# A change to a kernel

A Trainium2 kernel in Tile for eight cores. Each change is traced through the code before it is run; then its result is given, and at the end why.

## The inputs

From the reference program:

~~~python
kernel_name = 'mk_xattn_ffn_d1_seqx_r4_f3a2e8'
~~~

The reference program's inputs, by name, type and shape, before any split over the cores:

~~~text
x: bfloat16 [8, 256, 256]
ctx_1024: bfloat16 [8, 256, 256]
mask_Bx1x1xS2_fk0: bfloat16 [8, 1, 1, 256]
L0_xattn_Wq: bfloat16 [256, 256]
L0_xattn_bq: bfloat16 [256]
L0_xattn_Wk: bfloat16 [256, 256]
L0_xattn_bk: bfloat16 [256]
L0_xattn_Wv: bfloat16 [256, 256]
L0_xattn_bv: bfloat16 [256]
L0_xattn_Wo: bfloat16 [256, 256]
L0_xattn_bo: bfloat16 [256]
L0_ffn_w_gate: bfloat16 [256, 8]
L0_ffn_c_fc: bfloat16 [8, 256, 768]
L0_ffn_c_proj: bfloat16 [8, 384, 256]
~~~

## The kernel

This version passes the check below.

~~~python
from contextlib import ExitStack
import numpy as np
import concourse.bass as bass
import concourse.tile as tile
from concourse import mybir
F32 = mybir.dt.float32
BF16 = mybir.dt.bfloat16
AF = mybir.ActivationFunctionType
OP = mybir.AluOpType
AX = mybir.AxisListType
SHARD = ("core_a", "core_b", "hbm")
GROUPS = [list(range(8))]
H, DH, D, S, E, FF = 16, 16, 256, 256, 8, 384
CAP = 1024.0
OKW = 2048.0
ALL_OK = 256 * (H * OKW + 2)
def input_shard_spec():
    return {
        "x": (SHARD, None, None),
        "ctx_1024": (SHARD, None, None),
        "mask_Bx1x1xS2_fk0": (SHARD, None, None, None),
    }
def kernel(tc, ins, outs):
    nc = tc.nc
    out = outs[0]
    x_d = ins["x"][0].rearrange("(t p) d -> p t d", p=128)
    c_d = ins["ctx_1024"][0].rearrange("(t p) d -> p t d", p=128)
    m_d = ins["mask_Bx1x1xS2_fk0"][0, 0]
    low_d = nc.inline_tensor(np.tril(np.ones((8, 8), np.float32), -1), name="low")
    ET = mybir.EngineType
    with (
        tc.sbuf_pool(name="w", bufs=1) as wp,
        tc.sbuf_pool(name="s", bufs=1) as sp,
        tc.sbuf_pool(name="r", bufs=3) as rp,
        tc.psum_pool(name="ps", bufs=3) as ps,
        ExitStack() as ctx,
        tc.manual_schedule(engines={ET.PE, ET.Activation, ET.DVE, ET.Pool}),
    ):
        big = tc.psum_pool(name="big", bufs=2)
        pb = big.__enter__()
        x_sb = [sp.tile([128, D], BF16, name=f"x_sb{t}") for t in range(2)]
        c_sb = [sp.tile([128, D], BF16, name=f"c_sb{t}") for t in range(2)]
        nc.sync.dma_start(out=x_sb[0][:], in_=x_d[:, 0, :])
        nc.scalar.dma_start(out=c_sb[0][:], in_=c_d[:, 0, :])
        W = {}
        def loadw(n):
            t = wp.tile([128, 2, D], BF16, name=n)
            nc.sync.dma_start(out=t[:], in_=ins["L0_xattn_" + n].rearrange("(k p) n -> p k n", p=128))
            W[n] = t
        def loadb(n):
            t = wp.tile([128, 2], BF16, name=n)
            nc.sync.dma_start(out=t[:], in_=ins["L0_xattn_" + n].rearrange("(k p) -> p k", p=128))
            W[n] = t
        def loadr(n):
            t = wp.tile([128, D], BF16, name=n)
            nc.sync.dma_start(out=t[:], in_=ins["L0_xattn_" + n].rearrange("(o n) -> o n", o=1).broadcast_to([128, D]))
            W[n] = t
        loadw("Wk")
        loadw("Wq")
        loadb("bk")
        loadr("bq")
        nc.sync.dma_start(out=c_sb[1][:], in_=c_d[:, 1, :])
        nc.sync.dma_start(out=x_sb[1][:], in_=x_d[:, 1, :])
        mkb = wp.tile([128, 2], BF16, name="mkb")
        nc.sync.dma_start(out=mkb[:], in_=m_d.rearrange("o (k p) -> p (o k)", p=128))
        loadw("Wv")
        loadr("bv")
        wo = wp.tile([128, 2, D], BF16, name="wo")
        for m in range(2):
            nc.sync.dma_start(out=wo[64 * m : 64 * m + 64], in_=ins["L0_xattn_Wo"][128 * m : 128 * m + 128, :].rearrange("(g q) n -> q g n", g=2))
        W["bo"] = wp.tile([128, D], BF16, name="bo")
        nc.gpsimd.memset(W["bo"][:], 0.0)
        nc.sync.dma_start(out=W["bo"][0:1, :], in_=ins["L0_xattn_bo"].rearrange("(o n) -> o n", o=1))
        wg = wp.tile([128, 2, E], BF16, name="wg")
        nc.sync.dma_start(out=wg[:], in_=ins["L0_ffn_w_gate"].rearrange("(k p) n -> p k n", p=128))
        fc, pj = [], []
        for e in range(E):
            t = wp.tile([128, 2, 2 * FF], BF16, name=f"fc{e}")
            nc.sync.dma_start(out=t[:], in_=ins["L0_ffn_c_fc"][e].rearrange("(k p) n -> p k n", p=128))
            fc.append(t)
            t = wp.tile([128, 3, D], BF16, name=f"pj{e}")
            nc.sync.dma_start(out=t[:], in_=ins["L0_ffn_c_proj"][e].rearrange("(k p) n -> p k n", p=128))
            pj.append(t)
        ones = wp.tile([128, 256], BF16, name="ones")
        nc.vector.memset(ones[:], 1.0)
        scr = {}
        def pace(n, cols=256):
            if "t" not in scr:
                scr["t"] = ps.tile([128, 256], F32, name="scr", tag="scr", bufs=1)
            for _ in range(n):
                nc.tensor.matmul(scr["t"][:, 0:cols], ones[:, 0:128], ones[:, 0:cols])
        pace(20, 128)
        warm = sp.tile([128, 1], F32, name="warm")
        nc.vector.memset(warm[:], 0.0)
        nc.scalar.activation(warm[:], warm[:], AF.Exp)
        ident = wp.tile([128, 128], BF16, name="ident")
        nc.gpsimd.memset(ident[:], 0.0)
        nc.gpsimd.affine_select(out=ident[:], in_=ident[:], compare_op=OP.not_equal, fill=1.0, base=0,
                                pattern=[[-1, 128]], channel_multiplier=1)
        eps = wp.tile([128, 1], F32, name="eps")
        nc.vector.memset(eps[:], 1e-5)
        mhalf = wp.tile([128, 1], F32, name="mhalf")
        nc.gpsimd.memset(mhalf[:], -0.5)
        eo = wp.tile([128, 2], F32, name="eo_sb")
        nc.vector.memset(eo[:, 0:1], 0.0)
        for r in range(4):
            nc.vector.memset(eo[32 * r : 32 * r + 16, 0:1], 1.0)
        nc.vector.tensor_scalar(eo[:, 1:2], eo[:, 0:1], -1.0, 1.0, OP.mult, OP.add)
        ebase = wp.tile([128, E], F32, name="ebase")
        nc.vector.memset(ebase[:], float(np.e))
        stx = [sp.tile([128, 9], F32, name=f"stx{i}") for i in range(3)]
        for i in range(3):
            nc.vector.memset(stx[i][:], 0.0)
            nc.vector.memset(stx[i][:, 8:9], D * 1e-5)
        va = sp.tile([128, 2, H, DH + 1], BF16, name="va")
        nc.vector.memset(va[:], 1.0)
        mvx = [sp.tile([128, 2], F32, name=f"mvx{i}") for i in range(3)]
        rsx = [sp.tile([128, 1], F32, name=f"rsx{i}") for i in range(3)]
        def ln_rs(i):
            nc.vector.bn_aggr(mvx[i][:], stx[i][:])
            nc.gpsimd.tensor_tensor(rsx[i][:], mvx[i][:, 1:2], mhalf[:], OP.pow)
        def center(dst, src, i):
            nc.vector.tensor_scalar(dst, src, mvx[i][:, 0:1], None, OP.subtract)
        def diag(i):
            dg = sp.tile([128, 128], BF16, name=f"dg{i}")
            nc.vector.tensor_scalar(dg[:], ident[:], rsx[i][:], None, OP.mult)
            return dg
        def ln_stats(src):
            st = rp.tile([128, nc.vector.BN_STATS_DIM], F32, name="st", tag="st", bufs=4)
            mv = rp.tile([128, 2], F32, name="mv", tag="mv", bufs=4)
            rs = rp.tile([128, 1], F32, name="rs", tag="rs", bufs=4)
            nc.vector.bn_stats(st[:], src)
            nc.vector.bn_aggr(mv[:], st[:])
            nc.vector.tensor_scalar(rs[:], mv[:, 1:2], 1e-5, None, OP.add)
            nc.gpsimd.tensor_tensor(rs[:], rs[:], mhalf[:], OP.pow)
            return mv, rs
        def ln_apply(dst, src, mv, rs):
            nc.vector.tensor_scalar(dst, src, mv[:, 0:1], rs[:], OP.subtract, OP.mult)
        def transp(src):
            tp = ps.tile([128, 2, 128], BF16, name="tp", tag="sm")
            for k in range(2):
                nc.tensor.transpose(tp[:, k, :], src[:, k * 128 : (k + 1) * 128], ident[:])
            return tp
        nc.vector.bn_stats(stx[0][:, 0:6], x_sb[0][:])
        ln_rs(0)
        xn = sp.tile([128, 2, D], BF16, name="xn")
        center(xn[:, 0, :], x_sb[0][:], 0)
        cT = [sp.tile([128, 2, 128], BF16, name=f"cT{c}") for c in range(2)]
        def ctransp(c):
            cT_ps = pb.tile([128, 2, 1024], BF16, name="cT_ps", tag="big")
            for k in range(2):
                nc.tensor.transpose(cT_ps[:, 0, k * 128 : (k + 1) * 128], c_sb[c][:, k * 128 : (k + 1) * 128], ident[:])
            nc.scalar.copy(cT[c][:].rearrange("p k n -> p (k n)"), cT_ps[:, 0, 0:256])
        ctransp(0)
        pace(2, 128)
        tp = pb.tile([128, 2, 1024], BF16, name="tp0", tag="big")
        for k in range(2):
            nc.tensor.transpose(tp[:, 0, k * 128 : (k + 1) * 128], xn[:, 0, k * 128 : (k + 1) * 128], ident[:])
        dg = diag(0)
        ds = sp.tile([128, 128], BF16, name="ds")
        dgl = sp.tile([128, 128], BF16, name="dgl")
        kz = [sp.tile([128, 2, S], BF16, name=f"kz{m}") for m in range(2)]
        bkf = sp.tile([128, 2], F32, name="bkf")
        bke = sp.tile([128, 2], F32, name="bke")
        mk = sp.tile([128, 2], F32, name="mk")
        nc.gpsimd.tensor_copy(bkf[:], W["bk"][:])
        nc.gpsimd.tensor_scalar(bke[:], eo[:], bkf[:, 1:2], None, OP.mult)
        nc.gpsimd.tensor_scalar(mk[:], mkb[:], -1e9, None, OP.mult)
        def kevac(c, m):
            cs = slice(c * 128, (c + 1) * 128)
            nc.vector.scalar_tensor_tensor(kz[m][:, :, cs], k_ps[(c, m)].unsqueeze(1).broadcast_to([128, 2, 128]), bkf[:, m : m + 1],
                                           eo[:].unsqueeze(2).broadcast_to([128, 2, 128]), OP.add, OP.mult)
        xnT = [sp.tile([128, 2, 128], BF16, name=f"xnT{t}") for t in range(2)]
        qT = [sp.tile([128, 2, 128], BF16, name=f"qT{t}") for t in range(2)]
        def qproj(q_ps, t, m):
            for k in range(2):
                nc.tensor.matmul(q_ps[m], W["Wq"][:, k, m * 128 : (m + 1) * 128], xnT[t][:, k, :], start=(k == 0), stop=False)
        def qbias(q_ps, by, m):
            nc.tensor.matmul(q_ps[m], W["bq"][:, m * 128 : (m + 1) * 128], by[:], start=False, stop=True)
        k_ps = {}
        def kproj(c):
            for m in range(2):
                k_ps[(c, m)] = ps.tile([128, 128], F32, name="k_ps", tag="sm")[:]
            for k in range(2):
                for m in range(2):
                    nc.tensor.matmul(k_ps[(c, m)], W["Wk"][:, k, m * 128 : (m + 1) * 128], cT[c][:, k, :], start=(k == 0), stop=(k == 1))
        nc.vector.tensor_copy(xnT[0][:].rearrange("p k n -> p (k n)"), tp[:, 0, 0:256])
        nc.vector.scalar_tensor_tensor(dgl[:], ident[:], rsx[0][:], dg[:], OP.mult, OP.subtract)
        nc.vector.tensor_scalar(ds[:], ident[:], rsx[0][:], mvx[0][:, 1:2], OP.mult, OP.mult)
        kproj(0)
        qb = pb.tile([128, 2, 512], F32, name="q_ps", tag="big")
        q_ps = [qb[:, m, 0:128] for m in range(2)]
        qproj(q_ps, 0, 0)
        rsb_sb = sp.tile([128, 128], F32, name="rsb_sb")
        rsb = ps.tile([128, 128], F32, name="rsb", tag="sm")
        nc.tensor.matmul(rsb[:], ones[:, 0:128], dg[:], start=True, stop=False)
        nc.tensor.matmul(rsb[:], ones[:, 0:128], dgl[:], start=False, stop=True)
        qproj(q_ps, 0, 1)
        kevac(0, 0)
        for pr in range(2):
            nc.scalar.activation(kz[1][:, pr, 0:128], k_ps[(0, 1)], AF.Identity, bias=bke[:, pr : pr + 1], scale=eo[:, pr : pr + 1])
            if pr == 0:
                nc.scalar.copy(rsb_sb[:], rsb[:])
        for m in range(2):
            qbias(q_ps, ds, m)
        for m in range(2):
            nc.vector.tensor_tensor(qT[0][:, m, :], q_ps[m], rsb_sb[:], OP.mult)
        ctransp(1)
        nc.vector.bn_stats(stx[1][:, 0:6], x_sb[1][:])
        ln_rs(1)
        pt = {}
        def logits(t, g, k):
            lg = pb.tile([128, 2, 4, 128], F32, name="lg", tag="big")
            for j in range(4):
                for rr in range(2):
                    r = 2 * g + rr
                    m, pr = j // 2, j % 2
                    sl = slice(32 * r, 32 * r + 32)
                    nc.tensor.matmul(lg[:, rr, j, :], kz[m][sl, pr, k * 128 : (k + 1) * 128], qT[t][sl, m, :], tile_position=(32 * r, 0))
            p = rp.tile([128, 2, 4, 128], BF16, name="p", tag="p", bufs=5)
            nc.scalar.activation(p[:], lg[:], AF.Exp, bias=mk[:, k : k + 1], scale=0.25)
            pt[(t, g, k)] = p
        v_ps = {}
        def vproj(t):
            v_ps[t] = ps.tile([128, D], F32, name="v_ps", tag="sm")
            for k in range(2):
                nc.tensor.matmul(v_ps[t][:], cT[t][:, k, :], W["Wv"][:, k, :], start=(k == 0), stop=(k == 1))
        def vevac(t):
            nc.vector.tensor_tensor(va[:, t, :, 0:DH], v_ps[t][:].rearrange("p (h d) -> p h d", h=H),
                                    W["bv"][:].rearrange("p (h d) -> p h d", h=H), OP.add)
        o_t, rc, at, w_t = {}, {}, {}, {}
        x2 = [sp.tile([128, D], F32, name=f"x2_{t}") for t in range(2)]
        x2n = [sp.tile([128, D], BF16, name=f"x2n{t}") for t in range(2)]
        hT = [sp.tile([128, 2, 128], BF16, name=f"hT{t}") for t in range(2)]
        atT = [sp.tile([128, 2, 128], BF16, name=f"atT{t}") for t in range(2)]
        selok = [sp.tile([128, E + H], BF16, name=f"selok{t}") for t in range(2)]
        sel = [selok[t][:, 0:E] for t in range(2)]
        wt = [sp.tile([128, E], F32, name=f"wt{t}") for t in range(2)]
        def av(t, g, k):
            if k == 0:
                o_t[(t, g)] = ps.tile([128, 8, DH + 1], F32, name="o_ps", tag="sm")
            if g == 0 and k == 0:
                rc[t] = sp.tile([128, H, 1], F32, name=f"rc{t}")
                at[t] = sp.tile([128, H, DH], BF16, name=f"at{t}")
            for rr in range(2):
                for j in range(4):
                    m, pr = j // 2, j % 2
                    h = 8 * m + 2 * (2 * g + rr) + pr
                    nc.tensor.matmul(o_t[(t, g)][:, 4 * m + 2 * rr + pr, :], pt[(t, g, k)][:, rr, j, :], va[:, k, h, :],
                                     start=(k == 0 and rr == 0 and j == 0), stop=(k == 1 and rr == 1 and j == 3))
        def norm(t, g):
            hs_ = slice(8 * g, 8 * g + 8)
            o_ps = o_t[(t, g)]
            nc.vector.reciprocal(rc[t][:, hs_, :], o_ps[:, :, DH : DH + 1])
            nc.vector.tensor_tensor(at[t][:, hs_, :], o_ps[:, :, 0:DH], rc[t][:, hs_, :].broadcast_to([128, 8, DH]), OP.mult)
        def at_transp_pe(t, g):
            tpa[(t, g)] = ps.tile([128, 128], BF16, name="tpa", tag="sm")
            nc.tensor.transpose(tpa[(t, g)][:], at[t][:, 8 * g : 8 * g + 8, :].rearrange("p h d -> p (h d)"), ident[:])
        def at_evac(t, g):
            nc.vector.tensor_copy(atT[t][:, g, :], tpa[(t, g)][:])
        def at_transp(t, g):
            at_transp_pe(t, g)
            at_evac(t, g)
        tpa = {}
        def resid(t):
            w_t[t] = ps.tile([128, D], F32, name="w_ps", tag="sm")
            nc.tensor.matmul(w_t[t][:], ident[:], x_sb[t][:], start=True, stop=False)
            nc.tensor.matmul(w_t[t][:], ones[:, 0:128], W["bo"][:], start=False, stop=False)
        def oproj(t, g):
            nc.tensor.matmul(w_t[t][:], atT[t][:, g, :], wo[:, g, :], start=False, stop=(g == 1))
        def okay(t):
            okt = sp.tile([128, H], F32, name=f"okt{t}")
            rcf = rc[t][:].rearrange("p h o -> p (h o)")
            nc.gpsimd.tensor_scalar(okt[:], rcf, 1e-30, OKW, OP.is_ge, OP.mult)
            nc.gpsimd.tensor_scalar(rcf, rcf, 1e30, None, OP.is_le)
            nc.gpsimd.tensor_tensor(selok[t][:, E : E + H], okt[:], rcf, OP.mult)
        gx = {}
        def gate_pe(t):
            g_ps = ps.tile([128, E], F32, name="g_ps", tag="sm")
            for k in range(2):
                nc.tensor.matmul(g_ps[:], hT[t][:, k, :], wg[:, k, :], start=(k == 0), stop=(k == 1))
            gl = sp.tile([128, E], F32, name=f"gl{t}")
            nc.scalar.copy(gl[:], g_ps[:])
            gx[t] = gl
        def gate1(t):
            gl = gx[t]
            top = sp.tile([128, 8], F32, name=f"top{t}")
            ex = sp.tile([128, E], F32, name=f"ex{t}")
            nc.vector.max(top[:], gl[:])
            nc.gpsimd.tensor_scalar(sel[t], gl[:], top[:, 1:2], None, OP.is_ge)
            nc.gpsimd.tensor_scalar(ex[:], gl[:], top[:, 0:1], None, OP.subtract)
            nc.gpsimd.tensor_tensor(ex[:], ebase[:], ex[:], OP.pow)
            gx[t] = ex
        sms = [sp.tile([128, 1], F32, name=f"sm{t}") for t in range(2)]
        def gate2(t, i):
            ex = gx[t]
            if i == 0:
                nc.vector.reduce_sum(sms[t][:], ex[:], axis=AX.X)
            elif i == 1:
                nc.vector.reciprocal(sms[t][:], sms[t][:])
            else:
                nc.vector.scalar_tensor_tensor(wt[t][:], ex[:], sms[t][:], sel[t], OP.mult, OP.mult)
        hps, hs, acc = {}, {}, {}
        def up(t, e, cut=False):
            parts = [(0, 2), (2, 3), (3, 5), (5, 6)] if cut else [(0, 3), (3, 6)]
            sl = rp.tile([128, 384], BF16, name="sl", tag="sl", bufs=3)
            hp = []
            for lo, hi in parts:
                bank = ph.tile([128, 384], F32, name="hp", tag="hp")
                for j in range(lo, hi):
                    for k in range(2):
                        nc.tensor.matmul(bank[:, (j - lo) * 128 : (j - lo + 1) * 128], fc[e][:, k, j * 128 : (j + 1) * 128], hT[t][:, k, :],
                                         start=(k == 0), stop=(k == 1))
                if hi <= 3:
                    nc.scalar.activation(sl[:, lo * 128 : hi * 128], bank[:, 0 : (hi - lo) * 128], AF.Silu)
                else:
                    hp.append((bank, lo - 3, hi - 3))
            hps[(t, e)] = (hp, sl)
        def glu(t, e):
            hp, sl = hps.pop((t, e))
            hs[(t, e)] = []
            for bank, lo, hi in hp:
                n = (hi - lo) * 128
                hh = rp.tile([128, n], BF16, name="hh", tag=f"hh{n}", bufs=7)
                nc.vector.tensor_tensor(hh[:], bank[:, 0:n], sl[:, lo * 128 : hi * 128], OP.mult)
                hs[(t, e)] += [hh[:, j * 128 : (j + 1) * 128] for j in range(hi - lo)]
        res = [sp.tile([128, D], BF16, name=f"res{t}") for t in range(2)]
        every = [sp.tile([128, 8, D], BF16, name=f"every{t}") for t in range(2)]
        yps = {}
        def down_pe(t, e):
            hh = hs[(t, e)]
            yp = ps.tile([128, D], F32, name="yp", tag="sm")
            for j in range(3):
                nc.tensor.matmul(yp[:], hh[j], pj[e][:, j, :], start=(j == 0), stop=(j == 2))
            yps[(t, e)] = yp
        def accum(t, e):
            src = acc.get(t, x2[t])
            dst = res[t] if e == E - 1 else rp.tile([128, D], F32, name="acc", tag="acc", bufs=3)
            nc.vector.scalar_tensor_tensor(dst[:], yps[(t, e)][:], wt[t][:, e : e + 1], src[:], OP.mult, OP.add)
            acc[t] = dst
        def down(t, e):
            down_pe(t, e)
            accum(t, e)
        cm = sp.tile([1, E + H], F32, name="cm")
        cbad = sp.tile([1, 2], F32, name="cbad")
        call = sp.tile([1, 8, E], F32, name="call")
        cmine = sp.tile([1, E], F32, name="cmine")
        ctree = sp.tile([1, 4, E], F32, name="ctree")
        flag = sp.tile([1, 1], mybir.dt.int32, name="flag")
        def guard_counts():
            c_ps = ps.tile([1, E + H], F32, name="c_ps", tag="sm")
            for t in range(2):
                nc.tensor.matmul(c_ps[:], ones[:, 0:1], selok[t][:], start=(t == 0), stop=(t == 1))
            nc.scalar.activation(cm[:], c_ps[:], AF.Copy, accum_out=cbad[:, 0:1])
            nc.gpsimd.tensor_scalar(cbad[:, 1:2], cbad[:, 0:1], ALL_OK, -2 * CAP, OP.is_equal, OP.mult)
            nc.gpsimd.tensor_scalar(cmine[:], cm[:, 0:E], cbad[:, 1:2], 2 * CAP, OP.add, OP.add)
        def guard_flag():
            nc.gpsimd.tensor_tensor(ctree[:], call[:, 0:4], call[:, 4:8], OP.add)
            nc.gpsimd.tensor_tensor(ctree[:, 0:2], ctree[:, 0:2], ctree[:, 2:4], OP.add)
            nc.gpsimd.tensor_tensor(ctree[:, 0], ctree[:, 0], ctree[:, 1], OP.add)
            nc.gpsimd.tensor_scalar(ctree[:, 1], ctree[:, 0], CAP, None, OP.is_gt)
            nc.gpsimd.tensor_tensor(ctree[:, 1, 0:4], ctree[:, 1, 0:4], ctree[:, 1, 4:8], OP.add)
            nc.gpsimd.tensor_tensor(ctree[:, 1, 0:2], ctree[:, 1, 0:2], ctree[:, 1, 2:4], OP.add)
            nc.gpsimd.tensor_tensor(ctree[:, 1, 0:1], ctree[:, 1, 0:1], ctree[:, 1, 1:2], OP.add)
            nc.gpsimd.tensor_copy(flag[:], ctree[:, 1, 0:1])
        def send(t, pieces, guard=False):
            n = 128 // pieces
            sls = [slice(i * n, (i + 1) * n) for i in range(pieces)]
            with tc.collective(replica_groups=GROUPS, shared_outs=[every[t][:]] + ([call[:]] if guard else []), sems=pieces + guard) as cc:
                if guard:
                    g_inc = cc.remote_dma_broadcast_einops(call[:], cmine[:], remote_sem=cc.sems[pieces], repeat="R p f -> S p R f")
                incs = [cc.remote_dma_broadcast_einops(every[t][s_], res[t][s_], remote_sem=r_, repeat="R p f -> S p R f")
                        for s_, r_ in zip(sls, cc.sems)]
                for s_, r_, i_ in zip(sls, cc.sems, incs):
                    cc.wait_inc(r_, i_, acquire=[every[t][s_]])
                if guard:
                    cc.wait_inc(cc.sems[pieces], g_inc, acquire=[call[:]])
            for q, s_ in enumerate(sls):
                (nc.scalar if q % 2 else nc.sync).dma_start(out=out.rearrange("r (t p) d -> p t r d", p=128)[s_, t], in_=every[t][s_])
        def slow():
            cum = wp.tile([128, 128], BF16, name="cum")
            nc.gpsimd.affine_select(out=cum[:], in_=ones[:, 0:128], compare_op=OP.is_gt, fill=0.0, base=0,
                                    pattern=[[1, 128]], channel_multiplier=-1)
            mrow_b = sp.tile([128, S], BF16, name="mrow_b")
            nc.sync.dma_start(out=mrow_b[:], in_=m_d.broadcast_to([128, S]))
            mrow = sp.tile([128, S], F32, name="mrow")
            nc.gpsimd.tensor_scalar(mrow[:], mrow_b[:], -1e9, None, OP.mult)
            low = wp.tile([128, 8], F32, name="low_sb")
            nc.sync.dma_start(out=low[:], in_=low_d[bass.ds(nc.sync.partition_id(), 1), :].broadcast_to([128, 8]))
            for t in range(2):
                for g in range(2):
                    for i in range(8):
                        m, r, pr = i // 4, 2 * g + (i // 2) % 2, i % 2
                        h = 8 * m + 2 * r + pr
                        sl = slice(32 * r, 32 * r + 32)
                        lg = ph.tile([128, S], F32, name="lg", tag="hp")
                        nc.tensor.matmul(lg[:], qT[t][sl, m, :], kz[m][sl, pr, :], tile_position=(32 * r, 0))
                        sc = rp.tile([128, S], F32, name="sc", tag="sc")
                        nc.vector.scalar_tensor_tensor(sc[:], lg[:], 0.25, mrow[:], OP.mult, OP.add)
                        nm = rp.tile([128, 1], F32, name="nm", tag="nm")
                        nc.vector.reduce_max(nm[:], sc[:], axis=AX.X)
                        nc.vector.tensor_scalar(sc[:], sc[:], nm[:], None, OP.subtract)
                        p = rp.tile([128, S], BF16, name="ps_", tag="ps_")
                        nc.scalar.activation(p[:], sc[:], AF.Exp)
                        tp = transp(p)
                        pT = rp.tile([128, 2, 128], BF16, name="pT", tag="pT")
                        nc.vector.tensor_copy(pT[:], tp[:])
                        o_ps = ps.tile([128, DH + 1], F32, name="o_ps", tag="sm")
                        for k in range(2):
                            nc.tensor.matmul(o_ps[:], pT[:, k, :], va[:, k, h, :], start=(k == 0), stop=(k == 1))
                        rcs = rp.tile([128, 1], F32, name="rcs", tag="rcs")
                        nc.vector.reciprocal(rcs[:], o_ps[:, DH : DH + 1])
                        nc.vector.tensor_scalar(at[t][:, 8 * g + i, :], o_ps[:, 0:DH], rcs[:], None, OP.mult)
                resid(t)
                for g in range(2):
                    at_transp(t, g)
                    oproj(t, g)
                mv, rs = ln_stats(w_t[t][:])
                nc.vector.tensor_copy(x2[t][:], w_t[t][:])
                ln_apply(x2n[t][:], x2[t][:], mv, rs)
                tp = transp(x2n[t][:])
                nc.vector.tensor_copy(hT[t][:], tp[:])
                gate_pe(t)
                gl = gx[t]
                gate1(t)
                back = sp.tile([128, E], F32, name=f"back{t}")
                for e in range(E):
                    nc.vector.memset(back[:, e : e + 1], float(E - e))
                one = [sp.tile([128, E], F32, name=f"one{t}{i}") for i in range(2)]
                km = sp.tile([128, 8], F32, name=f"km{t}")
                for i in range(2):
                    nc.vector.max(km[:], gl[:])
                    nc.vector.scalar_tensor_tensor(one[i][:], gl[:], km[:, 0:1], back[:], OP.is_equal, OP.mult)
                    nc.vector.max(km[:], one[i][:])
                    nc.vector.tensor_scalar(one[i][:], one[i][:], km[:, 0:1], None, OP.is_equal)
                    if i == 0:
                        nc.vector.scalar_tensor_tensor(gl[:], one[i][:], -3e38, gl[:], OP.mult, OP.add)
                nc.vector.tensor_tensor(sel[t], one[0][:], one[1][:], OP.add)
                for i in range(3):
                    gate2(t, i)
            c_ps = ps.tile([128, 3, E], F32, name="c3_ps", tag="sm")
            nc.tensor.matmul(c_ps[:, 2, :], ones[:, 0:128], sel[0], start=True, stop=False)
            nc.tensor.matmul(c_ps[:, 2, :], ones[:, 0:128], sel[1], start=False, stop=True)
            nc.tensor.matmul(c_ps[:, 0, :], cum[:], sel[0], start=True, stop=True)
            nc.tensor.matmul(c_ps[:, 1, :], cum[:], sel[1], start=True, stop=False)
            nc.tensor.matmul(c_ps[:, 1, :], ones[:, 0:128], sel[0], start=False, stop=True)
            cnt = sp.tile([128, 3, E], F32, name="cnt")
            nc.vector.tensor_copy(cnt[:], c_ps[:])
            mine = sp.tile([128, E], F32, name="mine")
            nc.vector.tensor_copy(mine[:], cnt[:, 2, :])
            theirs = sp.tile([128, 8, E], F32, name="theirs")
            with tc.collective(replica_groups=GROUPS, shared_outs=[theirs[:]], sems=1) as cc:
                inc = cc.remote_dma_broadcast_einops(theirs[:], mine[:], remote_sem=cc.sems[0], repeat="R p f -> S p R f")
                cc.wait_inc(cc.sems[0], inc, acquire=[theirs[:]])
            nc.vector.tensor_tensor(theirs[:], theirs[:], low[:].unsqueeze(2).broadcast_to([128, 8, E]), OP.mult)
            pre = sp.tile([128, 1, E], F32, name="pre")
            nc.vector.reduce_sum(pre[:, 0, :], theirs[:].rearrange("p r e -> p e r"), axis=AX.X)
            pos = sp.tile([128, 2, E], F32, name="pos")
            nc.vector.tensor_tensor(pos[:], cnt[:, 0:2, :], pre[:].broadcast_to([128, 2, E]), OP.add)
            acc.clear()
            for t in range(2):
                nc.vector.scalar_tensor_tensor(wt[t][:], pos[:, t, :], CAP, wt[t][:], OP.is_lt, OP.mult)
                for e in range(E):
                    up(t, e)
                    glu(t, e)
                    down(t, e)
                send(t, 1)
        logits(0, 0, 0)
        logits(0, 1, 0)
        kproj(1)
        kevac(1, 0)
        ln_apply(xn[:, 1, :], x_sb[1][:], mvx[1], rsx[1])
        kevac(1, 1)
        pace(3)
        tp = transp(xn[:, 1, :])
        nc.vector.tensor_copy(xnT[1][:], tp[:])
        pace(1)
        logits(0, 0, 1)
        q1_ps = [ps.tile([128, 128], F32, name="q1_ps", tag="sm")[:] for m in range(2)]
        for m in range(2):
            qproj(q1_ps, 1, m)
            qbias(q1_ps, ident, m)
            nc.vector.tensor_copy(qT[1][:, m, :], q1_ps[m])
        logits(0, 1, 1)
        vproj(0)
        vevac(0)
        vproj(1)
        vevac(1)
        pace(2)
        logits(1, 0, 0)
        av(0, 0, 0)
        av(0, 0, 1)
        norm(0, 0)
        av(0, 1, 0)
        pace(1)
        av(0, 1, 1)
        norm(0, 1)
        logits(1, 0, 1)
        at_transp(0, 0)
        resid(0)
        oproj(0, 0)
        pace(2)
        at_transp(0, 1)
        logits(1, 1, 0)
        oproj(0, 1)
        nc.vector.bn_stats(stx[2][:, 0:6], w_t[0][:])
        ln_rs(2)
        center(x2n[0][:], w_t[0][:], 2)
        dg = diag(2)
        av(1, 0, 0)
        okay(0)
        logits(1, 1, 1)
        pace(1)
        av(1, 0, 1)
        pace(2)
        norm(1, 0)
        av(1, 1, 0)
        pace(1)
        tp = pb.tile([128, 8, 128], F32, name="tp2", tag="big")
        for k in range(2):
            nc.tensor.matmul(tp[:, k, :], x2n[0][:, k * 128 : (k + 1) * 128], dg[:])
        av(1, 1, 1)
        at_transp_pe(1, 0)
        nc.vector.tensor_copy(hT[0][:], tp[:, 0:2, :])
        nc.vector.tensor_copy(x2[0][:], w_t[0][:])
        at_evac(1, 0)
        big.__exit__(None, None, None)
        ph = ctx.enter_context(tc.psum_pool(name="hp", bufs=4, reuse_waits="tile"))
        up(0, 0)
        gate_pe(0)
        norm(1, 1)
        up(0, 1)
        gate1(0)
        glu(0, 0)
        at_transp_pe(1, 1)
        resid(1)
        up(0, 2)
        at_evac(1, 1)
        glu(0, 1)
        oproj(1, 0)
        oproj(1, 1)
        nc.scalar.copy(x2[1][:], w_t[1][:])
        down_pe(0, 0)
        up(0, 3)
        gate2(0, 0)
        glu(0, 2)
        gate2(0, 1)
        mv, rs = ln_stats(w_t[1][:])
        gate2(0, 2)
        nc.gpsimd.tensor_scalar(x2n[1][:], x2[1][:], mv[:, 0:1], rs[:], OP.subtract, OP.mult)
        okay(1)
        down_pe(0, 1)
        up(0, 4)
        glu(0, 3)
        accum(0, 0)
        accum(0, 1)
        units = [(t, e) for t in range(2) for e in range(E)]
        n = 2 * E
        for i in range(5, n):
            down_pe(*units[i - 3])
            if i == 6:
                tp = transp(x2n[1][:])
                nc.scalar.copy(hT[1][:], tp[:])
            if i == n - 1:
                down_pe(*units[-3])
            up(*units[i], cut=i == n - 1)
            if i == 7:
                gate_pe(1)
            if i == 8:
                gate1(1)
            glu(*units[i - 1])
            if i == 11:
                gate2(1, 2)
            accum(*units[i - 3])
            if i - 3 == E - 1:
                send(0, 1, True)
                guard_flag()
            if i in (9, 10):
                gate2(1, i - 9)
            if i == 9:
                guard_counts()
        accum(*units[-3])
        down_pe(*units[-2])
        glu(*units[-1])
        accum(*units[-2])
        down(*units[-1])
        send(1, 4)
        run = nc.values_load(flag[0:1, 0:1], min_val=0, max_val=E)
        with tc.If(run != 0):
            slow()
~~~

## The check

Each version is built for the chip and then run in the instruction-level simulator with its race detector on. The run must end, and the outputs must be finite and agree with the reference within bounds. A version can fail by a data race, a semaphore race, a deadlock, NaN or inf, wrong values, a read of memory that it has not written, or a refusal by the build. The simulator fills memory that was never written with NaN and refuses most reads of bytes that still belong to an earlier tile. Tile gives a tile its slot at its first write; tiles of one tag take their slots in the order in which the code first writes them, while other ready work may be reordered; a deadlock over slots is found when the kernel is built.

## Change 1, to the kernel above

~~~diff
--- before.py
+++ after.py
@@ -147,10 +147,8 @@
         center(xn[:, 0, :], x_sb[0][:], 0)
         cT = [sp.tile([128, 2, 128], BF16, name=f"cT{c}") for c in range(2)]
         def ctransp(c):
-            cT_ps = pb.tile([128, 2, 1024], BF16, name="cT_ps", tag="big")
-            for k in range(2):
-                nc.tensor.transpose(cT_ps[:, 0, k * 128 : (k + 1) * 128], c_sb[c][:, k * 128 : (k + 1) * 128], ident[:])
-            nc.scalar.copy(cT[c][:].rearrange("p k n -> p (k n)"), cT_ps[:, 0, 0:256])
+            cT_ps = transp(c_sb[c][:])
+            nc.scalar.copy(cT[c][:], cT_ps[:])
         ctransp(0)
         pace(2, 128)
         tp = pb.tile([128, 2, 1024], BF16, name="tp0", tag="big")
@@ -188,8 +186,7 @@
         nc.vector.scalar_tensor_tensor(dgl[:], ident[:], rsx[0][:], dg[:], OP.mult, OP.subtract)
         nc.vector.tensor_scalar(ds[:], ident[:], rsx[0][:], mvx[0][:, 1:2], OP.mult, OP.mult)
         kproj(0)
-        qb = pb.tile([128, 2, 512], F32, name="q_ps", tag="big")
-        q_ps = [qb[:, m, 0:128] for m in range(2)]
+        q_ps = [pb.tile([128, 2, 512], F32, name="q_ps", tag="big")[:, 0, 0:128] for m in range(2)]
         qproj(q_ps, 0, 0)
         rsb_sb = sp.tile([128, 128], F32, name="rsb_sb")
         rsb = ps.tile([128, 128], F32, name="rsb", tag="sm")
@@ -492,16 +489,14 @@
         av(0, 0, 1)
         norm(0, 0)
         av(0, 1, 0)
-        pace(1)
         av(0, 1, 1)
         norm(0, 1)
         logits(1, 0, 1)
+        resid(0)
         at_transp(0, 0)
-        resid(0)
-        oproj(0, 0)
-        pace(2)
         at_transp(0, 1)
         logits(1, 1, 0)
+        oproj(0, 0)
         oproj(0, 1)
         nc.vector.bn_stats(stx[2][:, 0:6], w_t[0][:])
         ln_rs(2)
@@ -516,7 +511,7 @@
         norm(1, 0)
         av(1, 1, 0)
         pace(1)
-        tp = pb.tile([128, 8, 128], F32, name="tp2", tag="big")
+        tp = pb.tile([128, 16, 128], BF16, name="tp2", tag="big")
         for k in range(2):
             nc.tensor.matmul(tp[:, k, :], x2n[0][:, k * 128 : (k + 1) * 128], dg[:])
         av(1, 1, 1)
~~~

### Trace

1. The diff, hunk by hunk.
 - `ctransp` takes its PSUM tile from `transp` (pool `ps`, tag "sm", 3 slots, [128, 2, 128] BF16) where it used pool `big`; the copy to `cT[c]` loses its rearrange.
 - `q_ps` becomes two tiles of tag "big" (2 slots of two banks), each used at `[:, 0, 0:128]`.
 - A `pace(1)` and a `pace(2)` go; `resid(0)` moves ahead of `at_transp(0, 0)`; `oproj(0, 0)` moves behind `logits(1, 1, 0)`.
 - `tp2` changes from [128, 8, 128] F32 to [128, 16, 128] BF16, tag "big". It is the output of two `nc.tensor.matmul` calls.

2. PSUM space. `big` is 2 slots x 4096 B = 4 banks, "sm" is 3 banks, "scr" is 1: 8 banks of 8. `transp`'s tile is 2 * 128 * 2 = 512 B, inside one bank. `tp2` was 8 * 128 * 4 = 4096 B and is now 16 * 128 * 2 = 4096 B. No growth, so space closes.

3. `ctransp`. `transp` is defined above the first call and writes `tp[:, k, :]` from `src[:, k * 128 : (k + 1) * 128]`, with `c_sb[c][:]` as source. Source, identity and output are all BF16. The copy `nc.scalar.copy(cT[c][:], cT_ps[:])` has [128, 2, 128] on both sides. Every byte read has been written by k = 0 and k = 1. Each transpose writes 128 contiguous 2-byte elements from a 4-byte boundary, so pairing leaves them in place. Legal.

4. Could the extra "sm" tiles deadlock early on? First writes: cT_ps(0) slot 0, k_ps(0,0) slot 1, k_ps(0,1) slot 2, then `rsb`, which needs slot 0. That is freed by the scalar copy into `cT[0]`, which `kproj(0)` needs anyway and which precedes the `kz[1]` activations on ScalarE. Next is cT_ps(1), which can take slot 1 after `kevac(0, 0)`. On VectorE that stands behind the `xnT[0]` copy, `dgl` and `ds`, none of which needs cT_ps(1). The following k_ps(1,0) and k_ps(1,1) can take slots 2 and 0, in whichever order they come free: slot 2 is freed by the two ScalarE activations, slot 0 by `nc.scalar.copy(rsb_sb[:], rsb[:])`. `transp(xn[:, 1, :])` can take slot 1, freed by the second `ctransp` copy. No cycle.

5. Could two `q_ps` tiles beside `tp0` deadlock in two slots? `tp0` takes slot 0. `q_ps[0]` is first written in `qproj(q_ps, 0, 0)` and takes slot 1. `q_ps[1]` is first written in `qproj(q_ps, 0, 1)` and needs slot 0, freed by `nc.vector.tensor_copy(xnT[0]...)`. That copy depends only on `tp0`, and `qproj` reads `xnT[0]` anyway. The first two `lg` tiles take slots 1 and 0 after the `qT[0]` multiplies, which read both q tiles and need only `rsb_sb` and the `ds` bias matmuls. Closed.

6. Does the split change accumulation? Each q group starts with `start=(k == 0)`, has a middle matmul, and stops in `qbias`. Formerly m = 0 and m = 1 sat in different banks of one tile (512 F32 = 2 KiB per m); now they sit in different tiles. Neither group's start touches the other's bank, so the sums stand.

7. `resid(0)` moved. The "sm" order becomes v_ps(0) A, v_ps(1) B, o_ps(0,0) C, o_ps(0,1) A, w_ps B, tpa(0,0) C, tpa(0,1) A. The letters show rotation; the true starting slot does not matter. w_ps waits for `vevac(1)`, already issued. tpa(0,0) waits for `norm(0, 0)`, tpa(0,1) for `norm(0, 1)`; both precede. `resid` reads `x_sb[0]`, `W["bo"]`, `ident` and `ones`, all written far earlier.

8. The later tiles: w_ps keeps B until the `x2[0]` copy. o_ps(1,0) takes C after `at_evac(0, 0)`, o_ps(1,1) takes A after `at_evac(0, 1)`, and tpa(1,0) takes C after `norm(1, 0)`, which the code issues first. The w_ps group stays open across the transposes, but those write other tiles' banks, so its bits survive. `oproj(0, 0)` and `oproj(0, 1)` still follow their evacuations, and `stop=(g == 1)` is still last. The `lg` and `p` order is untouched. The removed `pace` calls only wrote `scr`, which nothing reads.

9. `tp2`. The writer is `nc.tensor.matmul(tp[:, k, :], x2n[0][:, k * 128 : (k + 1) * 128], dg[:])`. Both operands are BF16 and the output tile is now BF16 too. Is this a transpose in the hardware's sense? Mathematically it gives the transpose of `x2n[0]` scaled by the diagonal `dg`, but the call is `matmul`, and `dg` is not an identity: `diag(i)` multiplies `ident` by `rsx[i]`. So the transpose exception cannot apply through this instruction.

10. The Trainium skill's PSUM page states that on this chip TensorE writes fp32 to PSUM, except for transposes, which write the input dtype uncast; its TensorE page names FP32 accumulation into PSUM. A plain matmul with a 2-byte PSUM output is therefore not an operand the chip accepts. The other matmul outputs in this kernel are F32: `scr`, `k_ps`, `q_ps`, `q1_ps`, `rsb`, `lg`, `v_ps`, `o_ps`, `w_ps`, `g_ps`, `hp`, `yp`, `c_ps`. The BF16 PSUM tiles `tp0`, `tp`, `tpa` are written only by `nc.tensor.transpose`. The changed tile breaks that division.

11. Would it matter numerically if accepted? `hT[0]` is BF16 and takes the value in `nc.vector.tensor_copy(hT[0][:], tp[:, 0:2, :])`; each of the two matmuls is a single product group, so early rounding would give nearly the same value. Wrong values are thus unlikely; the question is acceptance alone. The text of the builder's matmul check is not printed, which leaves some uncertainty.

12. Weighing. Slots, order and accumulation in the first three hunks close in steps 3 to 8. The one fault is the BF16 output of an ordinary matmul on `tp2`, met when that instruction is built, before anything runs and on every schedule. The forecast is a refusal by the build.

Verdict before the run: the build refuses it (chance of passing: 17 in 100).

### Result

The version was refused by the build.

~~~text
AssertionError: matmul output must be fp32 out.dtype=bfloat16
~~~

## Trying a fix

Steps 9 and 10 found this fault. The message's `out.dtype=bfloat16` is the dtype of `tp2`, [128, 16, 128] BF16, which `nc.tensor.matmul(tp[:, k, :], ...)` with `dg[:]` writes. The repair has to make that output F32; [128, 8, 128] keeps 4096 B.

~~~diff
--- before.py
+++ after.py
@@ -512,5 +512,5 @@
         av(1, 1, 0)
         pace(1)
-        tp = pb.tile([128, 16, 128], BF16, name="tp2", tag="big")
+        tp = pb.tile([128, 8, 128], F32, name="tp2", tag="big")
         for k in range(2):
             nc.tensor.matmul(tp[:, k, :], x2n[0][:, k * 128 : (k + 1) * 128], dg[:])
~~~

With `tp2` in F32 every plain matmul writes an F32 tile, and the BF16 PSUM tiles are written by transposes alone. The slot stays 4096 B, so PSUM remains at 8 banks. The risk is a fault that the refusal hid: a slot cycle from `ctransp` in tag "sm", the two `q_ps` tiles, or the earlier `resid(0)`. Steps 4, 5, 7 and 8 close these orders, so a pass is likely. Chance of passing: 88 in 100.

The patched version passed the check.

The patched version passed: the run confirms the refusal is gone and the rest of the change holds in the simulator; it was not run on a chip. The patch cures the fault for the check and adds no order. It gives up the change's BF16 `tp2` line. The code shows no other place to mend: the remaining BF16 PSUM tiles are written by transposes. No run tested a remaining hunk alone.

## Why change 1 failed

The rule is that an ordinary matmul's output has to be fp32, whatever its right operand holds; a scaled `ident` does not turn the call into a transpose. The builder asserts it, and the Trainium skill's PSUM page gives the same for trn2. Before the change the F32 declaration of `tp2` protected the two matmuls. The rounding to BF16 belongs in the copy into `hT[0]`.

On a chip. The build refuses this version, so no program exists and nothing reaches a chip.

The trace in hindsight. Steps 9 and 10 decided it: step 9 separated the scaled-diagonal matmul from a transpose, and step 10 applied the output rule.

Step 11 left open whether the builder checks matmul outputs; the message settles that it does. Its remark that wrong values were unlikely was not tested, since the refused version never ran. The slot, order and accumulation reasoning of steps 3 to 8 is supported by the patched version, which keeps those hunks together and passes in the simulator. The trace named no second fault, and the run showed none.

To carry over. When a change alters the dtype of a PSUM tile, find the instruction that writes it: on trn2 a BF16 tile is legal for a transpose of BF16 data, while a plain matmul needs F32, even when it multiplies by a diagonal to transpose.
